# A change to a kernel

A Trainium2 kernel in raw Bass. Each change is traced through the code before it is run; then its result is given, and at the end why.

## The inputs

The reference program's inputs, by name, type and shape:

~~~text
x: float32 [1, 2048, 256]
ctx_768: float32 [1, 1601, 192]
mask_BxS2_bf1: bool [1, 1601]
L0_xattn_g_norm: float32 [256]
L0_xattn_null_kv: float32 [2, 64]
L0_xattn_Wq: float32 [256, 1024]
L0_xattn_Wkv: float32 [192, 2048]
L0_xattn_Wout: float32 [1024, 256]
L0_xattn_g_out: float32 [256]
L0_ffn_k0: bool [512, 1024]
L0_ffn_k1: bool [1024, 1024]
L0_ffn_k2: bool [1024, 256]
L0_ffn_s0: float32 []
L0_ffn_s1: float32 []
L0_ffn_s2: float32 []
~~~

## The kernel

This version passes the check below. Parts that the changes do not touch are left out, as marked.

~~~python
from contextlib import ExitStack
import concourse.bass as bass
from concourse import mybir
F32 = mybir.dt.float32
F32R = mybir.dt.float32r
U8 = mybir.dt.uint8
ALU = mybir.AluOpType
ACT = mybir.ActivationFunctionType
AX = mybir.AxisListType
P = 128
SEQ, DIM = 2048, 256
CTX, CDIM = 1601, 192
HEADS, HD = 16, 64
INNER = HEADS * HD
PAIRS = HEADS // 2
QT = SEQ // P
QB, QW = 4, 512
DC = DIM // P
KEYS = CTX + 1
KT = (KEYS + P - 1) // P
# ... lines 21 to 24 left out
KCH = KPAD // 4
MXW = 402
MXH = 2 * MXW
FF = 1024
FK = FF // P
EPS = 1e-5
SCALE = float(HD) ** -0.5
MASKED = -30000.0
STEPS = QB * KT
RING = 4
CREDIT = 4
assert STEPS % RING == 0 and 4 * MXW >= KEYS and 4 * MXW <= KPAD and KPAD % 4 == 0
L_STEPS = {qb: KT * (qb + 1) + 2 for qb in range(QB - 1)}
def plan_side(first, last):
    plan = {s: [] for s in range(STEPS + 1)}
    if not first:
        plan[2].append(("LP", QB - 1))
    for qb, s in L_STEPS.items():
# ... lines 43 to 48 stand in the diff
            plan[4 + c].append(("Q", c))
        busy = [x for s in L_STEPS.values() for x in (s, s + 1)]
        steps = [s for s in range(SA_FIRST, SA_LAST + 1) if s not in busy]
        halves = 4 * QT
        for i, s in enumerate(steps):
            for j in range(i * halves // len(steps), (i + 1) * halves // len(steps)):
                plan[s].append(("SA", j // (2 * QT), j % (2 * QT) // 2, j % 2))
        plan[31].append(("MX", 0))
        plan[50].append(("MX", 1))
    n = 0
    out = {}
    for s in range(STEPS + 1):
        out[s] = []
        for job in plan[s]:
            out[s].append((n, job))
            n += 1
    return out, n
def plan_head():
    values = iter([("V", h, part) for h in range(2 * KT) for part in range(2)])
    order = [("CT", i) for i in range(CT_N)] + [("K", c) for c in range(4)]
    order += [next(values) for _ in range(V_FIRST)]
    def queries(c):
        return [("XT", 2 * c), next(values), ("XT", 2 * c + 1), next(values), ("Q", c), next(values)]
    order += queries(0) + queries(1)
    n = 0
    for c in range(4):
        for g in range(2):
            for qt in range(4 * c, 4 * c + 4):
                for half in range(2):
                    if (c, g, qt, half) == (3, 1, 13, 1):
                        order.append(("MX", 0))
                    order.append(("SA", g, qt, half))
                    n += 1
                    if n % 7 in (0, 2, 4, 6):
                        order += [job for job in (next(values, None),) if job]
        if c + 2 < 4:
            order += queries(c + 2)
    order.append(("MX", 1))
    assert not list(values)
    out, n = [], 0
    for job in order:
        if job[0] in ("CT", "XT", "V"):
            out.append((None, job))
        else:
            out.append((n, job))
            n += 1
    return out, n
CT_N = (KT + 1) // 2
# ... lines 97 to 105 stand in the diff
assert SIDE_N % 2 == 0 and TOTAL_N % 2 == 0
def gpsimd_sums(g, s, last):
    if g == 0:
        return True
    return s % 3 == 0 if last else SA_FIRST <= s <= SA_LAST + 2 and s % 2 == 0
def plan_chain():
    roots, steps = [], []
    for k in range(8):
        if k < 4:
            roots.append(("A", k))
            steps.append(("A1", k))
        if 1 <= k < 5:
            roots.append(("B", k - 1))
            steps += [("B1", k - 1), ("B2", k - 1), ("B3", k - 1), ("B4", k - 1)]
        if 2 <= k < 6:
            steps.append(("C1", k - 2))
    return {r: n for n, r in enumerate(roots)}, {s: n + 1 for n, s in enumerate(steps)}
SQ, ORDER = plan_chain()
CHAIN_N = len(ORDER)
# ... lines 125 to 132 left out
def xattn_ffn_kernel(nc, x, ctx_in, mask, g_norm, null_kv, wq, wkv, wout, g_out, k0, k1, k2, s0, s1, s2, out):
    v_dram = nc.dram_tensor("v_scratch", [PAIRS, P, KT, P], F32, kind="Internal").ap()
    o_dram = nc.dram_tensor("o_scratch", [PAIRS, P, SEQ], F32, kind="Internal").ap()
    with ExitStack() as es:
        def psum(name, shape):
            return es.enter_context(nc.psum_tensor(name, shape, F32))
        def sem(name):
            return es.enter_context(nc.semaphore(name))
        start = (nc.sbuf_base + 63) // 64 * 64
        at = {"": start}
        def sb(name, shape, dt=F32, region=""):
            size = 1
            for n in shape[1:]:
                size *= n
            size = (size * (1 if dt == U8 else 4) + 63) // 64 * 64
            t = nc.alloc_sbuf_tensor_at(name, shape, dt, offset=at[region])
            at[region] += size
            return t
# ... lines 151 to 156 stand in the diff
        scol = sb("scol", [P, 3])
        s2x8 = sb("s2x8", [P, 1])
        mxh = sb("mxh", [P, 2, QT, 2])
        mx = sb("mx", [P, 2, QT])
        rowbuf = [sb(f"rowbuf{g}", [QT, P], F32R) for g in range(2)]
        wqp = [sb(f"wqp{u}", [P, DC, P]) for u in range(2)]
# ... lines 163 to 165 left out
        def operands(u):
            for g in range(2):
                qdup[u].append(sb(f"qdup{u}{g}", [P, SEQ], F32R))
                qrest[u].append(sb(f"qrest{u}{g}", [P, SEQ], F32R))
                khl[u].append(sb(f"khl{u}{g}", [P, KPAD], F32R))
                krest[u].append(sb(f"krest{u}{g}", [P, KPAD], F32R))
        at["tail0"] = at[""]
        operands(0)
        at["w02"] = at[""]
        xT = sb("xT", [P, DC, SEQ])
        at["head"] = at["tail1"] = at[""]
        operands(1)
# ... lines 178 to 183 stand in the diff
        oraw = [sb(f"oraw{r}", [P, QW]) for r in range(2)]
        rec = [sb(f"rec{r}", [P, QW]) for r in range(2)]
        onorm = [sb(f"onorm{r}", [P, QW]) for r in range(2)]
        end_all = at[""]
        assert end_all <= nc.sbuf_usable_end, end_all
        xs = sb("xs", [P, QT, DIM], region="head")
# ... lines 190 to 195 left out
        grow = sb("grow", [DC, P], region="head")
# ... lines 197 to 201 left out
        assert at["head"] <= end_operands1
        wo_sb = sb("wo_sb", [P, PAIRS, DIM], region="tail0")
        k0raw = sb("k0raw", [P, 2 * DC, FF], U8, region="tail0")
        k1raw = sb("k1raw", [P, FK, FF], U8, region="tail0")
        k2raw = sb("k2raw", [P, FK, DIM], U8, region="tail0")
        otb = sb("otb", [P, PAIRS, QW], region="tail0")
        xres = sb("xres", [P, QT, DIM], region="tail0")
        gout = sb("gout", [P, DIM], region="tail0")
        at["small"] = at["tail0"]
        end_operands0 = at["w02"]
        w0 = sb("w0", [P, DC, FF], F32R, region="w02")
        w2 = sb("w2", [P, FK, DIM], F32R, region="w02")
        assert at["w02"] <= at["tail1"]
        ysb = [sb(f"ysb{r}", [P, DIM], region="tail1") for r in range(2)]
        w1 = sb("w1", [P, FK, FF], F32R, region="tail1")
        yhi = sb("yhi", [P, DC, QW], F32R, region="tail1")
        ylo = sb("ylo", [P, DC, QW], F32R, region="tail1")
        h0hi = sb("h0hi", [P, FK, QW], F32R, region="tail1")
        h0lo = sb("h0lo", [P, FK, QW], F32R, region="tail1")
        h1hi = sb("h1hi", [P, FK, QW], F32R, region="tail1")
        h1lo = sb("h1lo", [P, FK, QW], F32R, region="tail1")
        hf = [sb(f"hf{r}", [P, QW], region="tail1") for r in range(2)]
        fT = [sb(f"fT{m}", [P, QW], region="tail1") for m in range(DC)]
        attn = [sb(f"attn{r}", [P, DIM], region="small") for r in range(2)]
        obuf = [sb(f"obuf{r}", [P, DIM], region="tail1") for r in range(2)]
        cst = [sb(f"cst{r}", [P, 2, 6], region="small") for r in range(2)]
# ... lines 228 to 233 stand in the diff
        ps_o = [psum(f"ps_o{r}", [P, 512]) for r in range(2)]
# ... lines 235 to 241 stand in the diff
        ld_gn, gT_made, gcol_made = sem("ld_gn"), sem("gT_made"), sem("gcol_made")
        ident_made = sem("ident_made")
        clear_ctx = sem("clear_ctx")
# ... lines 245 to 252 left out
        side_made = [sem(f"side_made{r}") for r in range(2)]
        side_free = [sem(f"side_free{r}") for r in range(2)]
# ... lines 255 to 262 left out
        pv_done = sem("pv_done")
        sum_done = [sem(f"sum_done{g}") for g in range(2)]
        o_copied = sem("o_copied")
        rec_made = sem("rec_made")
# ... lines 267 to 273 stand in the diff
        h_made, h_free = sem("h_made"), sem("h_free")
        split_step = sem("split_step")
        cv_made, csd_made = sem("cv_made"), sem("csd_made")
        cstep = sem("cstep")
        stood = sem("stood")
        y_made, yhi_made, y_split = sem("y_made"), sem("yhi_made"), sem("y_split")
# ... lines 280 to 283 left out
        def slot_of(j, pair):
            if pair is None:
                return j % 2, j // 2
            if isinstance(pair[0], int) and pair[0] == 0:
                j += HEAD_N
                return j % 2, j // 2
            j += BEFORE_1
            return j % 2, j // 2 + (pair[0] - 1) * (SIDE_N // 2)
        FIRST_PAIR, LAST_PAIR = (0, 0, 0), (PAIRS - 1, (PAIRS - 1) // 2, (PAIRS - 1) % 2)
        def after(pair):
            if pair is None:
# ... lines 295 to 297 left out
        def pair_loop(eng, body):
            body(FIRST_PAIR, PLAN_FIRST, True, False)
            with eng.Fori(0, PAIRS // 2 - 1) as it:
                body((2 * it + 1, it, 1), PLAN, False, False)
                body((2 * it + 2, it + 1, 0), PLAN, False, False)
            body(LAST_PAIR, PLAN_LAST, False, True)
        def turns_before(b):
            return 0 if isinstance(b, int) and b == 0 else 8 * b - 4
        def add_tile(eng, n, s, g):
            qb, kt = s // KT, s % KT
            a = acc[g][qb % 2][:, :]
            eng.wait_ge(p_made[g], 1 + STEPS * n + s + 1)
# ... lines 310 to 316 stand in the diff
            eng.dma_start(wkp0[u][:, :], wkv[0:P, bass.ds(c, P)]).then_inc(w_loaded[u], 16)
            eng.dma_start(wkp1[u][0:CDIM - P, :], wkv[P:CDIM, bass.ds(c, P)]).then_inc(w_loaded[u], 16)
        @block.sync
        def _(sp):
# ... lines 321 to 358 left out
            for _, job in HEAD:
# ... lines 360 to 365 left out
                elif job == ("K", 3):
                    copy_k(0, 0)
                elif job[0] == "Q":
                    copy_q(0, 0, slice(job[1] * QW, (job[1] + 1) * QW), job[1] + 1, q0_copied[job[1]])
                elif job == ("MX", 0):
                    sp.wait_ge(init, 11)
                    set_shift(0, 0, 0)
                elif job[0] == "MX":
                    set_shift(0, 0, 1)
            def load_ot(b):
                sp.dma_start(otb[:, :, :], o_dram[:, :, bass.ds(b * QW, QW)].rearrange("k p q -> p k q")).then_inc(ot_loaded, 16)
            def body(pair, plan, first, last):
# ... lines 378 to 382 left out
                if not last:
# ... lines 384 to 387 left out
                    if not first:
                        store_o(n - 1, QB - 1)
                        sp.wait_ge(pv_done, CREDIT + STEPS * n)
                    sp.dma_start(vp[nu][:, :, :], v_dram[nn]).then_inc(v_loaded, 16)
                    copy_q(nn, nu, slice(0, SEQ), 4, q_copied)
                else:
                    store_o(n - 1, QB - 1)
                    sp.wait_ge(pv_done, CREDIT + STEPS * n)
                    sp.dma_start(k0raw[:, :, :], k0.rearrange("(c p) n -> p c n", p=P)).then_inc(ld_raw, 16)
                    sp.dma_start(k2raw[:, :, :], k2.rearrange("(c p) n -> p c n", p=P)).then_inc(ld_raw, 16)
                    sp.dma_start(k1raw[:, :, :], k1.rearrange("(c p) n -> p c n", p=P)).then_inc(ld_raw, 16)
                    sp.dma_start(wo_sb[:, :, :], wout.rearrange("(c p) n -> p c n", p=P)).then_inc(ld_tail, 16)
                    sp.dma_start(xres[:, :, :], x[0].rearrange("(t p) d -> p t d", p=P)).then_inc(ld_tail, 16)
                    sp.dma_start(gout[:, :], g_out.unsqueeze(0).broadcast_to([P, DIM])).then_inc(ld_tail, 16)
# ... lines 402 to 407 left out
                if last:
                    sp.wait_ge(o_stored[0], 16 * 2 * PAIRS)
# ... lines 410 to 415 left out
            pair_loop(sp, body)
            def store_out(b):
                for t in range(4):
# ... lines 419 to 430 stand in the diff
            store_out(QB - 1)
            for r in range(2):
                sp.wait_ge(out_stored[r], 16 * (1 + 2 * QB))
        @block.gpsimd
        def _(gp):
            gp.memset(ctxA[:, NULL_TILE, :], 0.0).then_inc(clear_ctx, 1)
            gp.memset(mask8[:, :], 0).then_inc(clear_ctx, 1)
            gp.memset(ident[:, :], 0.0).then_inc(ident_made, 1)
            gp.wait_ge(ident_made, 1)
            gp.affine_select(out=ident[:, :], in_=ident[:, :], compare_op=ALU.not_equal, fill=1.0, base=0,
# ... lines 441 to 444 left out
            gp.wait_ge(clear_ctx, 2)
            gp.memset(wv1[CDIM - P:C1, :], 0.0).then_inc(init, 1)
            for u in range(2):
# ... lines 448 to 453 stand in the diff
            gp.affine_select(out=ctxA[:, NULL_TILE, CDIM + 1:CAUG], in_=ctxA[:, NULL_TILE, CDIM + 1:CAUG],
                             compare_op=ALU.not_equal, fill=1.0, base=-NULL_ROW, pattern=[[0, 1]],
                             channel_multiplier=1).then_inc(null_set, 1)
# ... lines 457 to 476 left out
            def body(pair, plan, first, last):
                n, half, u = pair
                def normalise(n, qb):
                    gp.wait_ge(rec_made, 4 * n + qb + 1)
                    gp.wait_ge(o_copied, 2 + 4 * n + qb + 1)
                    gp.wait_ge(o_stored[qb % 2], 16 * (1 + 2 * n + qb // 2))
                    gp.tensor_tensor(onorm[qb % 2][:, :], oraw[qb % 2][:, :], rec[qb % 2][:, :],
                                     ALU.mult).then_inc(norm_done, 1)
                for s in range(STEPS):
                    for g in range(2):
                        if s % KT and gpsimd_sums(g, s, last):
                            add_tile(gp, n, s, g)
                    if s == L_STEPS[0] - KT + 2 and not first:
                        normalise(n - 1, QB - 1)
# ... lines 491 to 496 stand in the diff
            gp.sem_inc(o_stored[0], 16)
            gp.sem_inc(o_stored[1], 16)
            gp.sem_inc(sum_done[0], CREDIT)
# ... lines 500 to 507 stand in the diff
            act.sem_inc(p_made[0], 1)
            act.sem_inc(p_made[1], 1)
            act.sem_inc(f_free, 3)
            def wait_side(j, pair):
                slot, before = slot_of(j, pair)
                act.wait_ge(side_made[slot], before + 1)
                return slot
            def side(j, job, pair):
                nxt, _, nu = after(pair)
                if job[0] == "K":
                    if job[1] == 0 and pair is not None:
# ... lines 519 to 521 left out
                    slot = wait_side(j, pair)
                    cols = slice(job[1] * KCH, (job[1] + 1) * KCH)
                    for g in range(2):
                        act.activation(khl[nu][g][hi_rows(g), cols], ps_side[slot][hi_rows(g), 0, 0:KCH],
                                       ACT.Copy).then_inc(k_hi, 1)
                elif job[0] == "Q":
                    slot = wait_side(j, pair)
                    cols = slice(job[1] * QW, (job[1] + 1) * QW)
                    for g in range(2):
                        act.activation(qdup[nu][g][hi_rows(g), cols], ps_side[slot][hi_rows(g), 0, :],
                                       ACT.Copy).then_inc(q_hi, 1)
                elif job[0] == "MX":
                    slot = wait_side(j, pair)
                    g = job[1]
                    act.wait_ge(shift_set, 32 * nxt)
                    act.activation(rowbuf[g][:, :], ps_side[slot][0:QT, 0, 0:P], ACT.Copy,
                                   scale=-1.0).then_inc(row_made[g], 1)
                    act.wait_ge(row_made[g], nxt + 1)
                    act.sem_inc(side_free[slot], 1)
            def evac_v(h):
# ... lines 542 to 545 left out
                act.activation(vsb[kt % 2][:, half * 512:(half + 1) * 512], ps_o[h % 2][:, :],
                               ACT.Copy).then_inc(vh_free, 1)
            roots = iter(range(4))
            def root():
                c = next(roots)
                act.wait_ge(ln_var, c + 1)
                act.activation(sd[:, 4 * c:4 * c + 4], mv[:, 4 * c:4 * c + 4, 1], ACT.Sqrt, scale=1.0 + EPS,
                               bias=eps2col[:, :]).then_inc(ln_sd, 1)
            act.wait_ge(init, 5)
            for n, job in HEAD:
                if job[0] == "CT":
# ... lines 557 to 560 left out
                    act.activation(cT0[:, cols], ps_s[i % 2][:, 0:tiles * P], ACT.Copy)
                    act.activation(cT1[:, cols], ps_s[i % 2][0:C1, 2 * P:(2 + tiles) * P], ACT.Copy).then_inc(tr_free, 1)
                    if i >= CT_N - 2:
                        root()
                elif job[0] == "XT":
# ... lines 566 to 568 left out
                    for c in range(DC):
                        copied = act.activation(xT[:, c, t * P:(t + 2) * P], ps_s[i % 2][:, c * 2 * P:(c + 1) * 2 * P],
                                                ACT.Copy, scale=gcol[:, c:c + 1])
                    copied.then_inc(tr_free, 1)
                elif job[0] == "V":
# ... lines 574 to 581 left out
            def body(pair, plan, first, last):
                n, half, u = pair
                def copy_o(n, qb):
                    act.wait_ge(pv_done, CREDIT + STEPS * n + KT * (qb + 1))
                    act.wait_ge(norm_done, 4 * n + qb + 1)
                    act.activation(oraw[qb % 2][:, :], ps_o[qb % 2][:, :], ACT.Copy).then_inc(o_copied, 1)
                for s in range(STEPS):
                    kt = s % KT
                    freed = consumed(s - RING) + CREDIT if s >= RING else consumed(STEPS + s - RING) + CREDIT - (KT - 1) * QB
                    for g in range(2):
                        act.wait_ge(s_made[g], STEPS * n + s + 1)
                        act.wait_ge(pv_done, STEPS * n + s + 1)
                        act.wait_ge(sum_done[g], (KT - 1) * QB * n + freed)
                        act.activation(prob[g][s % RING][:, :], ps_s[g][:, :], ACT.Exp,
                                       bias=keybias[:, kt:kt + 1], scale=SCALE).then_inc(p_made[g], 1)
                    for j, job in plan[s]:
# ... lines 598 to 600 left out
                    if s == 0 and not first:
                        copy_o(n - 1, QB - 1)
                if last:
# ... lines 604 to 628 stand in the diff
                act.activation(hf[j % 2][:, :], ps_f[j % 3], ACT.Relu, scale=scale).then_inc(h_made, 1)
                act.wait_ge(h_made, 16 * b + j + 1)
                act.sem_inc(f_free, 1)
            def tail(b, with_next):
                for m in range(8):
                    relu(b, m, scol[:, 0:1])
                for m in range(8):
                    if with_next:
                        chain(b + 1, m)
                    relu(b, 8 + m, scol[:, 1:2])
                for m in range(DC):
                    j = 16 + m
                    act.wait_ge(f_made, 18 * b + j + 1)
                    act.activation(fT[m][:, :], ps_f[j % 3], ACT.Copy, scale=s2x8[:, :]).then_inc(fT_made, 1)
                    act.wait_ge(fT_made, DC * b + m + 1)
                    act.sem_inc(f_free, 1)
            act.wait_ge(ld_g, 48)
            act.wait_ge(s2_made, 1)
# ... lines 647 to 650 left out
        def _(dve):
            dve.sem_inc(sum_done[1], CREDIT)
            dve.sem_inc(c_free, 2)
            dve.sem_inc(out_stored[0], 16)
            dve.sem_inc(out_stored[1], 16)
            dve.sem_inc(t_free, 2)
            dve.sem_inc(h_free, 2)
# ... lines 658 to 663 left out
            dve.tensor_scalar(ctxA[:, :, CDIM], m13[:, :], -1.0, 1.0, ALU.mult, ALU.add).then_inc(flag_made, 1)
            dve.tensor_tensor(keybias[:, :], m13[:, :], ctxA[:, :, CDIM + 1], ALU.add).then_inc(keybias_made, 1)
            dve.wait_ge(keybias_made, 1)
            dve.tensor_scalar(keybias[:, :], keybias[:, :], -1.0, -MASKED, ALU.add, ALU.mult).then_inc(keybias_made, 1)
            dve.wait_ge(gT_made, 1)
            dve.tensor_copy(gcol[:, :], ps_o[1][:, 0:DC]).then_inc(gcol_made, 1)
            dve.wait_ge(ld_ctx, 32)
            for i in range(CT_N):
                for kt in range(2 * i, min(2 * i + 2, KT)):
                    masked = dve.tensor_scalar(ctxA[:, kt, 0:CDIM], ctxA[:, kt, 0:CDIM], m13[:, kt:kt + 1], None, ALU.mult)
                masked.then_inc(ctx_masked, 1)
            def statistics(c):
                dve.wait_ge(ld_x[c], 16)
                for t in range(4 * c, 4 * c + 4):
                    dve.bn_stats(st[:, t, :], xs[:, t, :]).then_inc(ln_stats, 1)
                dve.wait_ge(ln_stats, 4 * (c + 1))
                for t in range(4 * c, 4 * c + 4):
                    got = dve.bn_aggr(mv[:, t, :], st[:, t, :])
                got.then_inc(ln_var, 1)
            def normalise(c):
# ... lines 684 to 687 left out
                for t in range(4 * c, 4 * c + 4):
                    dve.tensor_scalar(xs[:, t, :], xs[:, t, :], mv[:, t, 0:1], rs[:, t:t + 1],
                                      ALU.subtract, ALU.mult).then_inc(ln_out, 1)
            def side(j, job, pair):
                nxt, _, nu = after(pair)
                slot, before = slot_of(j, pair)
                if job[0] in "KQ":
                    c = job[1]
                    if job[0] == "K":
                        w, hi, whole, rest, lo_done = KCH, khl, k_hi, khl, k_lo
                    else:
                        w, hi, whole, rest, lo_done = QW, qdup, q_hi, qrest, q_lo
                    cols = slice(c * w, (c + 1) * w)
                    for g in range(2):
                        dve.wait_ge(whole, 8 * nxt + 2 * c + g + 1)
                        rows = lo_rows(g) if job[0] == "K" else hi_rows(g)
                        last = dve.tensor_tensor(rest[nu][g][rows, cols], ps_side[slot][hi_rows(g), 0, 0:w],
                                                 hi[nu][g][hi_rows(g), cols].bitcast(F32), ALU.subtract)
                        last.then_inc(lo_done, 1)
                    dve.wait_ge(lo_done, 8 * nxt + 2 * c + 2)
                    dve.sem_inc(side_free[slot], 1)
                elif job[0] == "SA":
                    _, g, qt, half = job
                    dve.wait_ge(side_made[slot], before + 1)
                    dve.reduce_max(mxh[:, g, qt, half:half + 1], ps_side[slot][:, :, 0:MXW], AX.XY).then_inc(side_free[slot], 1)
# ... lines 713 to 718 stand in the diff
                    dve.wait_ge(side_made[slot], before + 1)
                    dve.wait_ge(norm_done, block + 1)
                    dve.reciprocal(rec[qb % 2][:, :], ps_side[slot][:, 0, :]).then_inc(rec_made, 1)
                    dve.wait_ge(rec_made, block + 1)
                    dve.sem_inc(side_free[slot], 1)
# ... lines 724 to 727 left out
            beside_k = {0: lambda: statistics(2), 1: lambda: statistics(3), 2: lambda: normalise(2), 3: lambda: normalise(3)}
            for j, job in HEAD:
                if j is not None:
# ... lines 731 to 736 stand in the diff
                    for j, job in plan[s]:
# ... lines 738 to 743 stand in the diff
                        dve.tensor_tensor(w0[:, :, :], k0raw[:, 0:DC, :], k0raw[:, DC:2 * DC, :], ALU.subtract).then_inc(w_small_made, 1)
                        dve.tensor_scalar(w2[:, :, :], k2raw[:, :, :], 2.0, -1.0, ALU.mult, ALU.add).then_inc(w_small_made, 1)
# ... lines 746 to 768 stand in the diff
                    dve.sem_inc(stood, 1)
                    step(dve.bn_stats(cst[i % 2][:, 1, :], xr), ("B4", i))
                    dve.sem_inc(stood, 1)
# ... lines 772 to 778 stand in the diff
                        dve.wait_ge(t_made, turns_before(b) + i - 1)
# ... lines 780 to 797 stand in the diff
                dve.tensor_copy(hi[:, j % 8, :], hf[j % 2][:, :]).then_inc(split_step, 1)
                dve.wait_ge(split_step, 16 * b + j + 1)
# ... lines 800 to 811 stand in the diff
                    xr = xres[:, bass.ds(4 * b + t, 1), :].rearrange("p a d -> p (a d)")
# ... lines 813 to 818 stand in the diff
        @block.tensor
        def _(pe):
            pe.sem_inc(pv_done, CREDIT)
            pe.wait_ge(maskf_made, 1)
            pe.wait_ge(ident_made, 2)
            pe.transpose(ps_o[0][:, 0:KT], maskf[:, :], ident[0:KT, 0:KT]).then_inc(maskT_made, 1)
            pe.wait_ge(ld_gn, 16)
            pe.transpose(ps_o[1][:, 0:DC], grow[:, :], ident[0:DC, 0:DC]).then_inc(gT_made, 1)
# ... lines 827 to 840 left out
            def side(j, job, pair):
                nxt, nhalf, nu = after(pair)
                slot, before = slot_of(j, pair)
                if not (pair is None and before == 0):
                    pe.wait_ge(side_free[slot], before)
                ps = ps_side[slot]
                if job[0] == "K":
# ... lines 848 to 850 left out
                    pe.matmul(ps[:, 0, 0:KCH], wkp0[nu][:, :], cT0[:, cols], start=True, stop=False)
                    pe.matmul(ps[:, 0, 0:KCH], wkp1[nu][:, :], cT1[:, cols], start=False, stop=True).then_inc(side_made[slot], 1)
                elif job[0] == "Q":
                    if pair is None:
                        pe.wait_ge(tr_free, CT_N + 2 * job[1] + 2)
                    cols = slice(job[1] * QW, (job[1] + 1) * QW)
                    for c in range(DC):
                        last = pe.matmul(ps[:, 0, :], wqp[nu][:, c, :], xT[:, c, cols], start=(c == 0), stop=(c == DC - 1))
                    last.then_inc(side_made[slot], 1)
                elif job[0] == "SA":
                    _, g, qt, half = job
                    if pair is None and qt % 4 == 0 and half == 0:
                        pe.wait_ge(q0_copied[qt // 4], 32)
                    elif (g, qt, half) == (0, 0, 0):
                        pe.wait_ge(q_copied, 32 * nxt)
                    if (g, qt, half) == (0, 0, 0):
                        pe.wait_ge(k_lo, 8 * (nxt + 1))
                    for j in range(2):
# ... lines 869 to 874 stand in the diff
                    pe.wait_ge(mx_made, 2 * nxt + g + 1)
                    pe.transpose(ps[0:QT, 0, 0:P], mx[:, g, :], ident[:, :]).then_inc(side_made[slot], 1)
                else:
                    qb = job[1]
                    block = QB * (pair[0] - 1 if job[0] == "LP" else pair[0]) + qb
                    for g in range(2):
                        pe.wait_ge(sum_done[g], CREDIT + (KT - 1) * (block + 1))
                        last = pe.matmul(ps[g * HD:(g + 1) * HD, 0, :], ones[:, :], acc[g][qb % 2][:, :], start=True, stop=True)
                    last.then_inc(side_made[slot], 1)
            for n, job in HEAD:
                if job[0] == "CT":
# ... lines 886 to 891 left out
                    for k in range(min(2, KT - 2 * i)):
                        pe.transpose(ps_s[i % 2][:, k * P:(k + 1) * P], ctxA[:, 2 * i + k, 0:P], ident[:, :])
                        last = pe.transpose(ps_s[i % 2][0:C1, (2 + k) * P:(3 + k) * P], ctxA[:, 2 * i + k, P:CAUG], ident[:, :])
# ... lines 895 to 898 left out
                elif job[0] == "XT":
# ... lines 900 to 904 left out
                    for c in range(DC):
                        for k in range(2):
                            last = pe.transpose(ps_s[i % 2][:, (2 * c + k) * P:(2 * c + k + 1) * P],
                                                xs[:, t + k, c * P:(c + 1) * P], ident[:, :])
                    last.then_inc(tr_made, 1)
                elif job[0] == "V":
# ... lines 911 to 914 left out
            def values(n, u, s):
                qb, kt = s // KT, s % KT
                if kt == 0:
                    pe.wait_ge(o_copied, 4 * n + qb + 1)
                for g in range(2):
                    pe.wait_ge(p_made[g], 1 + STEPS * n + s + 1)
                    last = pe.matmul(ps_o[qb % 2][hi_rows(g), :], vp[u][:, kt, hi_rows(g)], prob[g][s % RING][:, :],
                                     start=(kt == 0), stop=(kt == KT - 1))
                last.then_inc(pv_done, 1)
            def body(pair, plan, first, last):
# ... lines 925 to 932 left out
                for s in range(STEPS):
                    qb, kt = s // KT, s % KT
                    qs, ks = slice(qb * QW, (qb + 1) * QW), slice(kt * P, (kt + 1) * P)
                    for g in range(2):
                        pe.wait_ge(p_made[g], 1 + STEPS * n + s)
# ... lines 938 to 940 left out
                    for j, job in plan[s]:
                        side(j, job, pair)
                    if s:
                        values(n, u, s - 1)
                    elif not first:
                        values(n - 1, 1 - u, STEPS - 1)
                    if s == 0:
                        pe.wait_ge(v_loaded, 16 * (n + 1))
# ... lines 949 to 1012 stand in the diff
_INS = ["x", "ctx_768", "mask_BxS2_bf1", "L0_xattn_g_norm", "L0_xattn_null_kv", "L0_xattn_Wq", "L0_xattn_Wkv",
        "L0_xattn_Wout", "L0_xattn_g_out", "L0_ffn_k0", "L0_ffn_k1", "L0_ffn_k2", "L0_ffn_s0", "L0_ffn_s1", "L0_ffn_s2"]
def kernel(**inputs):
# ... lines 1016 to 1020 left out
    for name in _INS:
# ... lines 1022 to 1025 left out
        args.append(nc.dram_tensor(f"in_{name}", a.shape, mybir.dt.from_np(a.dtype), kind="ExternalInput").ap())
    out = nc.dram_tensor("out", (1, SEQ, DIM), F32, kind="ExternalOutput").ap()
# ... lines 1028 to 1030 left out
~~~

## The check

Each version is built for the chip and then run in the instruction-level simulator with its race detector on. The run must end, and the outputs must be finite and agree with the reference within bounds. A version can fail by a data race, a semaphore race, a deadlock, NaN or inf, wrong values, a read of memory that it has not written, or a refusal by the build. The simulator fills memory that was never written with NaN and refuses most reads of bytes that still belong to an earlier tile. The race detector takes semaphore waits and drains, with what follows from them, as order. Queue order serves between TensorE's matmuls and transposes, except in the row-tile case below; on another engine it does not order a compute instruction's write after an earlier compute instruction's read, whatever the distance. It also counts as data races, when nothing orders them, two engines on one PSUM bank and 32-partition quadrant, reads included; two matmuls from different row tiles of one tiling mode into one bank and quadrant; and two Pool instructions in which different Q7 cores both read or both write the same 16 partitions, the cores being counted from each operand's start partition. A wait on an engine's compute instruction covers its earlier compute instructions. Most reads of SBUF or PSUM bytes last written under another tensor's name are refused, padding included.

## Change 1, to the kernel above

~~~diff
--- before.py
+++ after.py
@@ -43,6 +43,8 @@
         plan[s].append(("L", qb))
     if last:
         plan[STEPS].append(("L", QB - 1))
+        plan[C_STEP].append(("C", 0))
+        plan[C_STEP + 2].append(("C", 1))
     else:
         for c in range(4):
             plan[c].append(("K", c))
@@ -97,9 +99,11 @@
 XT_N = QT // 2
 V_FIRST = 7
 SA_FIRST, SA_LAST = 10, 47
+C_STEP = 30
 PLAN_FIRST, FIRST_N = plan_side(True, False)
 PLAN, SIDE_N = plan_side(False, False)
 PLAN_LAST, LAST_N = plan_side(False, True)
+C_JOBS = [n for jobs in PLAN_LAST.values() for n, job in jobs if job[0] == "C"]
 HEAD, HEAD_N = plan_head()
 BEFORE_1 = HEAD_N + FIRST_N
 TOTAL_N = BEFORE_1 + (PAIRS - 2) * SIDE_N + LAST_N
@@ -151,6 +155,7 @@
         ident = sb("ident", [P, P])
         ones = sb("ones", [P, HD])
         epscol = sb("epscol", [P, 1])
+        minus_half = sb("minus_half", [P, 4])
         eps2col = sb("eps2col", [P, 1])
         keybias = sb("keybias", [P, KT])
         gcol = sb("gcol", [P, DC])
@@ -178,6 +183,7 @@
         end_operands1 = at[""]
         cT0 = sb("cT0", [P, KPAD])
         cT1 = sb("cT1", [C1, KPAD])
+        at["vp0"] = at[""]
         vp = [sb(f"vp{u}", [P, KT, P]) for u in range(2)]
         prob = [[sb(f"prob{g}{r}", [P, QW]) for r in range(RING)] for g in range(2)]
         acc = [[sb(f"acc{g}{r}", [P, QW]) for r in range(2)] for g in range(2)]
@@ -228,6 +234,11 @@
         cmv = [sb(f"cmv{r}", [P, 2, 2], region="small") for r in range(2)]
         csd = [sb(f"csd{r}", [P, 2], region="small") for r in range(2)]
         crs = [sb(f"crs{r}", [P, 2], region="small") for r in range(2)]
+        y0 = sb("y0", [P, 4, DIM], region="vp0")
+        y0st = sb("y0st", [P, 4, 6], region="vp0")
+        y0mv = [sb(f"y0mv{r}", [P, 4, 2], region="vp0") for r in range(2)]
+        y0var = [sb(f"y0var{r}", [P, 4], region="vp0") for r in range(2)]
+        y0rs = [sb(f"y0rs{r}", [P, 4], region="vp0") for r in range(2)]
         assert at["tail1"] <= end_all, (at["tail1"], end_all)
         assert at["small"] <= end_operands0, (at["small"], end_operands0)
         ps_s = [psum(f"ps_s{g}", [P, 512]) for g in range(2)]
@@ -235,7 +246,7 @@
         ps_side = [psum(f"ps_side{r}", [P, 2, 512]) for r in range(2)]
         ps_c = ps_s
         ps_t = ps_o
-        ps_f = [ps_side[0][:, 0, :], ps_side[0][:, 1, :], ps_side[1][:, 0, :]]
+        ps_f = [ps_side[0][:, 0, :], ps_side[0][:, 1, :], ps_side[1][:, 1, :]]
         ld_ctx, ld_mask, ld_x, ld_g = sem("ld_ctx"), sem("ld_mask"), [sem(f"ld_x{c}") for c in range(4)], sem("ld_g")
         ld_wv, ld_null = sem("ld_wv"), sem("ld_null")
         init = sem("init")
@@ -267,7 +278,9 @@
         norm_done = sem("norm_done")
         o_stored = [sem(f"o_stored{r}") for r in range(2)]
         ld_tail, ld_raw, ot_loaded = sem("ld_tail"), sem("ld_raw"), sem("ot_loaded")
-        s2_made, w_small_made, w1_made = sem("s2_made"), sem("w_small_made"), [sem("w1_made_act"), sem("w1_made_gpsimd")]
+        s2_made, w_small_made, w1_made = sem("s2_made"), sem("w_small_made"), sem("w1_made")
+        y0_stats, y0_var, y0_root = sem("y0_stats"), sem("y0_var"), sem("y0_root")
+        y0_step, y0_made, half_made = sem("y0_step"), sem("y0_made"), sem("half_made")
         c_made, c_free = sem("c_made"), sem("c_free")
         t_made, t_free = sem("t_made"), sem("t_free")
         f_made, f_free = sem("f_made"), sem("f_free")
@@ -310,7 +323,6 @@
             eng.wait_ge(sum_done[g], CREDIT + (KT - 1) * (QB * n + qb) + kt - 1)
             so_far = prob[g][(s - 1) % RING][:, :] if kt == 1 else a
             eng.tensor_tensor(a, so_far, prob[g][s % RING][:, :], ALU.add).then_inc(sum_done[g], 1)
-        W1_ACT = 3
         def load_pair_weights(eng, n, u):
             c = n * P
             eng.dma_start(wqp[u][:, :, :], wq[:, bass.ds(c, P)].rearrange("(c p) n -> p c n", p=P)).then_inc(w_loaded[u], 16)
@@ -419,12 +431,12 @@
                     sp.wait_ge(res_made, 4 * b + t + 1)
                     sp.dma_start(out[0, bass.ds(b * QW + t * P, P), :], obuf[t % 2][:, :]).then_inc(out_stored[t % 2], 16)
             sp.wait_ge(o_stored[1], 16 * 2 * PAIRS)
-            sp.wait_ge(c_made, 4)
+            sp.wait_ge(y0_var, 2)
             load_ot(1)
             for r in range(2):
                 sp.wait_ge(o_stored[r], 16 * (1 + 2 * PAIRS))
             with sp.Fori(0, QB - 2) as b:
-                sp.wait_ge(c_made, 4 * b + 8)
+                sp.wait_ge(c_made, 4 * b + 4)
                 load_ot(b + 2)
                 store_out(b)
             store_out(QB - 2)
@@ -448,6 +460,7 @@
                 gp.memset(wkp1[u][CDIM - P:C1, :], 0.0).then_inc(init, 1)
             gp.wait_ge(init, 4)
             gp.memset(epscol[:, :], EPS)
+            gp.memset(minus_half[:, :], -0.5).then_inc(half_made, 1)
             gp.memset(eps2col[:, :], EPS * EPS).then_inc(init, 1)
             gp.memset(ctxA[:, 0:NULL_TILE, CDIM + 1:CAUG], 0.0).then_inc(null_set, 1)
             gp.wait_ge(clear_ctx, 1)
@@ -491,6 +504,13 @@
                     for qb, step in L_STEPS.items():
                         if s == step + 2:
                             normalise(n, qb)
+                    if last and s in (C_STEP + 4, C_STEP + 8):
+                        r = (s - C_STEP - 4) // 4
+                        gp.wait_ge(half_made, 1)
+                        gp.wait_ge(y0_var, 2 + r)
+                        gp.tensor_scalar(y0var[r][:, :], y0mv[r][:, :, 1], EPS, None, ALU.add).then_inc(y0_root, 1)
+                        gp.wait_ge(y0_root, 2 * r + 1)
+                        gp.tensor_tensor(y0rs[r][:, :], y0var[r][:, :], minus_half[:, :], ALU.pow).then_inc(y0_root, 1)
                 if last:
                     normalise(n, QB - 1)
             gp.sem_inc(norm_done, 2)
@@ -500,8 +520,8 @@
             pair_loop(gp, body)
             gp.wait_ge(ld_raw, 48)
             gp.wait_ge(pv_done, CREDIT + STEPS * PAIRS)
-            for k in range(W1_ACT, FK):
-                gp.tensor_scalar(w1[:, k, :], k1raw[:, k, :], 2.0, -1.0, ALU.mult, ALU.add).then_inc(w1_made[1], 1)
+            for k in range(FK):
+                gp.tensor_scalar(w1[:, k, :], k1raw[:, k, :], 2.0, -1.0, ALU.mult, ALU.add).then_inc(w1_made, 1)
         @block.scalar
         def _(act):
             act.sem_inc(o_copied, 2)
@@ -604,25 +624,22 @@
                     copy_o(n, QB - 1)
             act.wait_ge(keybias_made, 2)
             pair_loop(act, body)
-            act.wait_ge(ld_raw, 48)
-            act.wait_ge(pv_done, CREDIT + STEPS * PAIRS)
-            for k in range(W1_ACT):
-                act.activation(w1[:, k, :], k1raw[:, k, :], ACT.Copy, scale=2.0, bias=-1.0).then_inc(w1_made[0], 1)
             def sqrt(i, r, n):
                 act.wait_ge(cv_made, n + 1)
                 act.activation(csd[i % 2][:, r:r + 1], cmv[i % 2][:, r, 1:2], ACT.Sqrt, bias=epscol[:, :]).then_inc(csd_made, 1)
+            def round_y(b, t):
+                act.wait_ge(t_made, turns_before(b) + t + 1)
+                act.activation(yhi[:, :, t * P:(t + 1) * P], ps_t[t % 2][:, 0:DIM].rearrange("p (c q) -> p c q", c=DC),
+                               ACT.Copy).then_inc(yhi_made, 1)
             def chain(b, k):
                 if k < 4:
-                    sqrt(k, 0, 8 * b + SQ[("A", k)])
+                    sqrt(k, 0, 8 * (b - 1) + SQ[("A", k)])
                 if 1 <= k < 5:
-                    sqrt(k - 1, 1, 8 * b + SQ[("B", k - 1)])
+                    sqrt(k - 1, 1, 8 * (b - 1) + SQ[("B", k - 1)])
                 if 4 <= k < 8:
-                    t = k - 4
-                    act.wait_ge(t_made, turns_before(b) + t + 1)
-                    act.activation(yhi[:, :, t * P:(t + 1) * P], ps_t[t % 2][:, 0:DIM].rearrange("p (c q) -> p c q", c=DC),
-                                   ACT.Copy).then_inc(yhi_made, 1)
-            for k in range(8):
-                chain(0, k)
+                    round_y(b, k - 4)
+            for t in range(4):
+                round_y(0, t)
             def relu(b, j, scale):
                 act.wait_ge(f_made, 18 * b + j + 1)
                 act.wait_ge(h_free, 16 * b + j + 1)
@@ -713,6 +730,15 @@
                     if (qt, half) == (QT - 1, 1):
                         dve.wait_ge(side_free[slot], before + 1)
                         dve.reduce_max(mx[:, g, :], mxh[:, g, :, :], AX.X).then_inc(mx_made, 1)
+                elif job[0] == "C":
+                    dve.wait_ge(side_made[slot], before + 1)
+                    dve.wait_ge(pv_done, CREDIT + STEPS * (PAIRS - 1))
+                    for t in range(2 * job[1], 2 * job[1] + 2):
+                        dve.bn_stats(y0st[:, t, :], ps_side[slot][:, t % 2, 0:DIM]).then_inc(y0_stats, 1)
+                    dve.wait_ge(y0_stats, 2 * job[1] + 2)
+                    for t in range(2 * job[1], 2 * job[1] + 2):
+                        got = dve.bn_aggr(y0mv[0][:, t, :], y0st[:, t, :])
+                    got.then_inc(y0_var, 1)
                 elif job[0] in ("L", "LP"):
                     qb = job[1]
                     block = 4 * (pair[0] - 1 if job[0] == "LP" else pair[0]) + qb
@@ -731,6 +757,29 @@
                     side(j, job, None)
                     if job[0] == "K":
                         beside_k[job[1]]()
+            def attn_block_0():
+                dve.wait_ge(y0_root, 2)
+                dve.wait_ge(ld_tail, 48)
+                for i in range(2):
+                    slot, before = slot_of(C_JOBS[i], LAST_PAIR)
+                    for t in range(2 * i, 2 * i + 2):
+                        dve.tensor_scalar(y0[:, t, :], ps_side[slot][:, t % 2, 0:DIM], y0mv[0][:, t, 0:1], y0rs[0][:, t:t + 1],
+                                          ALU.subtract, ALU.mult).then_inc(y0_step, 1)
+                for i in range(2):
+                    slot, before = slot_of(C_JOBS[i], LAST_PAIR)
+                    dve.wait_ge(y0_step, 2 * i + 2)
+                    dve.sem_inc(side_free[slot], 1)
+                for t in range(4):
+                    dve.tensor_tensor(y0[:, t, :], y0[:, t, :], gout[:, :], ALU.mult).then_inc(y0_step, 1)
+                dve.wait_ge(y0_step, 8)
+                dve.tensor_tensor(xres[:, 0:4, :], xres[:, 0:4, :], y0[:, :, :], ALU.add).then_inc(y0_step, 1)
+                dve.wait_ge(y0_step, 9)
+                for t in range(4):
+                    dve.bn_stats(y0st[:, t, :], xres[:, t, :]).then_inc(y0_stats, 1)
+                dve.wait_ge(y0_stats, 8)
+                for t in range(4):
+                    got = dve.bn_aggr(y0mv[1][:, t, :], y0st[:, t, :])
+                got.then_inc(y0_var, 1)
             def body(pair, plan, first, last):
                 n, half, u = pair
                 for s in range(STEPS):
@@ -738,6 +787,13 @@
                         side(j, job, pair)
                     if s % KT and not gpsimd_sums(1, s, last):
                         add_tile(dve, n, s, 1)
+                    if last and s == C_STEP + 4:
+                        attn_block_0()
+                    if last and s == C_STEP + 8:
+                        dve.wait_ge(y0_root, 4)
+                        for t in range(4):
+                            dve.tensor_scalar(y0[:, t, :], xres[:, t, :], y0mv[1][:, t, 0:1], y0rs[1][:, t:t + 1],
+                                              ALU.subtract, ALU.mult).then_inc(y0_made, 1)
                     if last and s == 20:
                         dve.wait_ge(ld_raw, 48)
                         dve.wait_ge(ld_g, 48)
@@ -746,23 +802,23 @@
                         dve.tensor_scalar(s2x8[:, :], scol[:, 2:3], 8.0, None, ALU.mult).then_inc(s2_made, 1)
             pair_loop(dve, body)
             def chain(b, k):
-                base = CHAIN_N * b
+                base = CHAIN_N * (b - 1)
                 def step(instruction, key):
                     instruction.then_inc(cstep, 1)
                     dve.wait_ge(cstep, base + ORDER[key])
                 if k < 4:
                     i = k
-                    dve.wait_ge(c_made, 4 * b + i + 1)
+                    dve.wait_ge(c_made, 4 * (b - 1) + i + 1)
                     step(dve.bn_stats(cst[i % 2][:, 0, :], ps_c[i % 2][:, 0:DIM]), ("A1", i))
                     dve.sem_inc(stood, 1)
                     dve.bn_aggr(cmv[i % 2][:, 0, :], cst[i % 2][:, 0, :]).then_inc(cv_made, 1)
                 if 1 <= k < 5:
                     i = k - 1
-                    dve.wait_ge(csd_made, 8 * b + SQ[("A", i)] + 1)
+                    dve.wait_ge(csd_made, 8 * (b - 1) + SQ[("A", i)] + 1)
                     step(dve.reciprocal(crs[i % 2][:, 0:1], csd[i % 2][:, 0:1]), ("B1", i))
                     dve.tensor_scalar(attn[i % 2][:, :], ps_c[i % 2][:, 0:DIM], cmv[i % 2][:, 0, 0:1], crs[i % 2][:, 0:1],
                                       ALU.subtract, ALU.mult).then_inc(c_free, 1)
-                    dve.wait_ge(c_free, 2 + 4 * b + i + 1)
+                    dve.wait_ge(c_free, 2 + 4 * (b - 1) + i + 1)
                     step(dve.tensor_tensor(attn[i % 2][:, :], attn[i % 2][:, :], gout[:, :], ALU.mult), ("B2", i))
                     xr = xres[:, bass.ds(4 * b + i, 1), :].rearrange("p a d -> p (a d)")
                     step(dve.tensor_tensor(xr, xr, attn[i % 2][:, :], ALU.add), ("B3", i))
@@ -772,7 +828,7 @@
                     dve.bn_aggr(cmv[i % 2][:, 1, :], cst[i % 2][:, 1, :]).then_inc(cv_made, 1)
                 if 2 <= k < 6:
                     i = k - 2
-                    dve.wait_ge(csd_made, 8 * b + SQ[("B", i)] + 1)
+                    dve.wait_ge(csd_made, 8 * (b - 1) + SQ[("B", i)] + 1)
                     step(dve.reciprocal(crs[i % 2][:, 1:2], csd[i % 2][:, 1:2]), ("C1", i))
                     xr = xres[:, bass.ds(4 * b + i, 1), :].rearrange("p a d -> p (a d)")
                     if i >= 2:
@@ -780,18 +836,17 @@
                     dve.tensor_scalar(ysb[i % 2][:, :], xr, cmv[i % 2][:, 1, 0:1], crs[i % 2][:, 1:2],
                                       ALU.subtract, ALU.mult).then_inc(y_made, 1)
                 if 4 <= k < 8:
-                    t = k - 4
-                    dve.wait_ge(yhi_made, 4 * b + t + 1)
-                    dve.tensor_tensor(ylo[:, :, t * P:(t + 1) * P], ps_t[t % 2][:, 0:DIM].rearrange("p (c q) -> p c q", c=DC),
-                                      yhi[:, :, t * P:(t + 1) * P].bitcast(F32), ALU.subtract).then_inc(y_split, 1)
-                    dve.wait_ge(y_split, 4 * b + t + 1)
-                    dve.sem_inc(t_free, 1)
+                    rest_of_y(b, k - 4)
+            def rest_of_y(b, t):
+                dve.wait_ge(yhi_made, 4 * b + t + 1)
+                dve.tensor_tensor(ylo[:, :, t * P:(t + 1) * P], ps_t[t % 2][:, 0:DIM].rearrange("p (c q) -> p c q", c=DC),
+                                  yhi[:, :, t * P:(t + 1) * P].bitcast(F32), ALU.subtract).then_inc(y_split, 1)
+                dve.wait_ge(y_split, 4 * b + t + 1)
+                dve.sem_inc(t_free, 1)
             dve.wait_ge(pv_done, CREDIT + STEPS * PAIRS)
-            dve.wait_ge(ld_tail, 48)
-            chain(0, 0)
+            for i in range(4):
+                rest_of_y(0, i)
             side(*PLAN_LAST[STEPS][0], LAST_PAIR)
-            for k in range(1, 8):
-                chain(0, k)
             def split(b, j):
                 hi, lo = (h0hi, h0lo) if j < 8 else (h1hi, h1lo)
                 dve.wait_ge(h_made, 16 * b + j + 1)
@@ -800,12 +855,15 @@
                 dve.tensor_tensor(lo[:, j % 8, :], hf[j % 2][:, :], hi[:, j % 8, :].bitcast(F32),
                                   ALU.subtract).then_inc(h_free, 1)
             def tail(b, with_next):
-                for j in range(8):
+                for j in range(2, 8):
                     split(b, j)
                 for j in range(8):
                     if with_next:
                         chain(b + 1, j)
                     split(b, 8 + j)
+                if with_next:
+                    for j in range(2):
+                        split(b + 1, j)
                 for t in range(4):
                     dve.wait_ge(t_made, 8 * b + (8 if with_next else 4) + t + 1)
                     dve.wait_ge(out_stored[t % 2], 16 * (1 + 2 * b + t // 2))
@@ -813,6 +871,8 @@
                     dve.tensor_tensor(obuf[t % 2][:, :], ps_t[t % 2][:, 0:DIM], xr, ALU.add).then_inc(res_made, 1)
                     dve.wait_ge(res_made, 4 * b + t + 1)
                     dve.sem_inc(t_free, 1)
+            for j in range(2):
+                split(0, j)
             with dve.Fori(0, QB - 1) as b:
                 tail(b, True)
             tail(QB - 1, False)
@@ -869,6 +929,15 @@
                         cols = slice(half * MXH + j * MXW, half * MXH + (j + 1) * MXW)
                         last = pe.matmul(ps[:, j, 0:MXW], qdup[nu][g][:, qt * P:(qt + 1) * P], khl[nu][g][:, cols],
                                          start=True, stop=True)
+                    last.then_inc(side_made[slot], 1)
+                elif job[0] == "C":
+                    if job[1] == 0:
+                        pe.wait_ge(ot_loaded, 16)
+                        pe.wait_ge(ld_tail, 48)
+                    for t in range(2 * job[1], 2 * job[1] + 2):
+                        for k in range(PAIRS):
+                            last = pe.matmul(ps[:, t % 2, 0:DIM], otb[:, k, t * P:(t + 1) * P], wo_sb[:, k, :],
+                                             start=(k == 0), stop=(k == PAIRS - 1))
                     last.then_inc(side_made[slot], 1)
                 elif job[0] == "MX":
                     g = job[1]
@@ -949,64 +1018,67 @@
                 if last:
                     values(n, u, STEPS - 1)
             pair_loop(pe, body)
-            pe.wait_ge(ld_tail, 48)
             def project_out(b, t):
                 if t == 0:
                     pe.wait_ge(ot_loaded, 16 * (b + 1))
-                pe.wait_ge(c_free, 4 * b + t + 1)
+                pe.wait_ge(c_free, 4 * (b - 1) + t + 1)
                 for k in range(PAIRS):
                     last = pe.matmul(ps_c[t % 2][:, 0:DIM], otb[:, k, t * P:(t + 1) * P], wo_sb[:, k, :],
                                      start=(k == 0), stop=(k == PAIRS - 1))
                 last.then_inc(c_made, 1)
-            def turn_y(b, t):
-                pe.wait_ge(y_made, 4 * b + t + 1)
+            def turn_y(b, t, tile):
                 pe.wait_ge(t_free, turns_before(b) + t + 1)
                 for c in range(DC):
-                    last = pe.transpose(ps_t[t % 2][:, c * P:(c + 1) * P], ysb[t % 2][:, c * P:(c + 1) * P], ident[:, :])
+                    last = pe.transpose(ps_t[t % 2][:, c * P:(c + 1) * P], tile[:, c * P:(c + 1) * P], ident[:, :])
                 last.then_inc(t_made, 1)
             def chain(b, k):
                 if k < 4:
                     project_out(b, k)
                 else:
-                    turn_y(b, k - 4)
-            chain(0, 0)
+                    t = k - 4
+                    pe.wait_ge(y_made, 4 * (b - 1) + t + 1)
+                    turn_y(b, t, ysb[t % 2])
             side(*PLAN_LAST[STEPS][0], LAST_PAIR)
-            for k in range(1, 4):
-                chain(0, k)
-            pe.wait_ge(o_copied, 2 + 4 * PAIRS)
-            for k in range(4, 8):
-                chain(0, k)
-            for r in range(2):
-                pe.wait_ge(side_free[r], TOTAL_N // 2)
+            pe.wait_ge(y0_made, 4)
+            for t in range(4):
+                if t < 2:
+                    pe.wait_ge(o_copied, 2 + 4 * PAIRS - 1 + t)
+                turn_y(0, t, y0[:, t, :])
+            pe.wait_ge(side_free[0], TOTAL_N // 2)
+            pe.wait_ge(side_free[1], TOTAL_N // 2 - 1)
             pe.wait_ge(w_small_made, 2)
-            def layer(b, j, weights, m, hi, lo, depth):
+            def layer(b, j, weights, m, hi, lo, depth, inputs_split=None):
                 pe.wait_ge(f_free, 18 * b + j + 1)
                 for k in range(depth):
+                    if inputs_split is not None:
+                        pe.wait_ge(h_free, 2 + inputs_split + k + 1)
                     for part in (hi, lo):
                         last = pe.matmul(ps_f[j % 3], weights[:, k, m * P:(m + 1) * P], part[:, k, :],
                                          start=(k == 0 and part is hi), stop=(k == depth - 1 and part is lo))
                 last.then_inc(f_made, 1)
+            def first_tiles(b):
+                pe.wait_ge(y_split, 4 * b + 4)
+                for m in range(2):
+                    layer(b, m, w0, m, yhi, ylo, DC)
             def tail(b, with_next):
-                pe.wait_ge(y_split, 4 * b + 4)
-                for m in range(8):
+                for m in range(2, 8):
                     layer(b, m, w0, m, yhi, ylo, DC)
-                pe.wait_ge(w1_made[0], W1_ACT)
-                pe.wait_ge(w1_made[1], FK - W1_ACT)
+                pe.wait_ge(w1_made, FK)
                 for m in range(8):
                     if with_next:
                         chain(b + 1, m)
-                    if m == 0:
-                        pe.wait_ge(h_free, 2 + 16 * b + 8)
-                    layer(b, 8 + m, w1, m, h0hi, h0lo, FK)
-                pe.wait_ge(h_free, 2 + 16 * b + 16)
+                    layer(b, 8 + m, w1, m, h0hi, h0lo, FK, 16 * b if m == 0 else None)
                 for m in range(DC):
-                    layer(b, 16 + m, w2, m, h1hi, h1lo, FK)
+                    layer(b, 16 + m, w2, m, h1hi, h1lo, FK, 16 * b + 8 if m == 0 else None)
+                if with_next:
+                    first_tiles(b + 1)
                 pe.wait_ge(fT_made, DC * (b + 1))
                 for t in range(4):
                     pe.wait_ge(t_free, 8 * b + (8 if with_next else 4) + t + 1)
                     for c in range(DC):
                         last = pe.transpose(ps_t[t % 2][:, c * P:(c + 1) * P], fT[c][:, t * P:(t + 1) * P], ident[:, :])
                     last.then_inc(t_made, 1)
+            first_tiles(0)
             with pe.Fori(0, QB - 1) as b:
                 tail(b, True)
             tail(QB - 1, False)
~~~

### Trace

1. Hunks in order.
 - `plan_side`: jobs `("C",0)` at step 30 and `("C",1)` at step 32 of the last pair; `C_JOBS` collects their numbers.
 - `minus_half` [P,4], and region `vp0` over `vp[0]`, holding `y0`, `y0st`, `y0mv`, `y0var`, `y0rs`.
 - `ps_f[2]` moves to `ps_side[1][:, 1, :]`.
 - `w1_made` becomes one semaphore; six are added.
 - SP: `load_ot(1)` waits `y0_var` 2; the loop waits `c_made` 4b+4.
 - GpSimd: memset of `minus_half`; at steps 34 and 38 an add and a `pow`; all eight `w1` slices.
 - ScalarE: the `w1` share and its `pv_done` wait go; `round_y` replaces block 0's chain.
 - VectorE: C statistics, `attn_block_0`, `y0` normalisation at step 38, chain counters shifted to b-1, splits 0 and 1 moved ahead.
 - TensorE: C matmuls, `turn_y(0, ...)` from `y0`, `first_tiles`, per-k `h_free` waits.

2. Numbering. STEPS = 52, KT = 13, `L_STEPS` = 15, 28, 41. FIRST_N = 3+4+4+64+2 = 77, SIDE_N = 78, HEAD_N = 74, BEFORE_1 = 151. The last plan is LP 0, L0 1, L1 2, C0 3, C1 4, L2 5, L3 6, so LAST_N = 7 and TOTAL_N = 151+468+7 = 626, even. C0 has 151+3 = 154: slot 0, before 77+234 = 311. C1: slot 1, before 311. L2: slot 0, before 312. L3: slot 1, before 312. Each slot ends at 313.

3. Are C's PSUM banks free and released? TensorE's `side` waits `side_free[slot]` 311, so L0 and L1 are out. Each job writes both banks of its slot by `t % 2`, one accumulation group per bank. VectorE reads them in `bn_stats`, then in the `y0` subtraction, and only after `dve.wait_ge(y0_step, 2 * i + 2)` increments `side_free`. L2 and L3 wait 312. `"C" in "KQ"` is false, and the printed part of ScalarE's `side` has no branch for C.

4. Can the C matmuls start? C0 needs `ot_loaded` 16 and `ld_tail` 48. SP waits `o_stored[0]` 256 in the last pair, which is credit plus 15 stores, thus pair 7's query block 0; GpSimd normalises that at step 17. The lines around the first `load_ot(0)` are left out. The printed wait needs nothing later than block 0, so no cycle shows. Even a preceding store of block 1 would need only GpSimd's step 30, and TensorE's visible order puts the step's side jobs after lines 938-940.

5. Do GpSimd and VectorE wait on each other? At s = 34 GpSimd does its adds, then waits `y0_var` 2, which VectorE gives at step 32. VectorE at 34 does its add (kt = 8; GpSimd's add at 33 comes before), then waits `y0_root` 2. At 36 GpSimd's group-1 add needs VectorE's 35, after `attn_block_0`, which needs only the first two roots. At 38 GpSimd waits `y0_var` 3, already given at 34, and VectorE waits `y0_root` 4 after its own add at 38. No cycle. TensorE's L2 at step 41 finds slot 0 freed at 34.

6. Does the `vp0` overlay clash? `vp[0]` is 13*128*4 = 6656 B. `y0` 4096, `y0st` padded 128, six padded 64 B tiles 384: 4608 B, inside. The last pair has u = 1. The final read of `vp[0]` is pair 6's step 51, and `dve.wait_ge(pv_done, CREDIT + STEPS * (PAIRS - 1))` covers it before the first write. GpSimd's writes follow through `y0_var`. No load for a further pair exists (`if not last`).

7. Same-engine hazards on VectorE. `bn_aggr` waits `y0_stats` 2, then 4, then 8. The second round of `bn_stats` rewrites `y0st` after the aggregations, ordered by `y0_var` 2 -> GpSimd -> `y0_root` 2. The `gout` multiply waits `y0_step` 4, the residual add 8, the statistics 9. Rewriting `y0` at step 38 follows waits on `y0_step` 9. All inputs start at partition 0, so no quadrant difference arises.

8. GpSimd operands: all SBUF. `y0mv[r][:, :, 1]` has both `bn_aggr` results for every t written. `minus_half` is waited through `half_made`, and `y0var` through `y0_root` 2r+1. The operands share one start partition, so the Q7 cores match. The Trainium skill does not say whether this engine takes `pow`; that stays a residual risk.

9. Does `tail1` overwrite `y0` early? With KPAD = KT*P, operands1 is 59392 B and `cT0`, `cT1` add 13312, so `vp0` begins at 72704 from `tail1`. `h0lo` covers 59392 to 75776, `h1hi` onward to 92160. So `h0lo` slices 6 and 7 overlap `y0`. They are written after `h_made`, thus after `f_made` of layers that TensorE issues after all four `turn_y(0, ...)`; the skill's PSUM page states MATMULs complete in program order. It closes.

10. Other overlaps now reached sooner: `hf[0]` sits on `acc[1][1]` and `hf[1]` on `oraw[0]`. TensorE reads `acc[1][1]` in L3, issued before `first_tiles`. GpSimd reads `oraw[0]` at step 43; L3 waits `sum_done[0]` for GpSimd's step 51 add, which covers it. `fT` and `obuf` sit on `oraw[1]` and `rec`, read by GpSimd's last normalise. Layers 8 onward wait `w1_made` 8, later on GpSimd than that normalise.

11. ScalarE lost its `pv_done` wait. Could `yhi` overwrite live operands1? `round_y(0,0)` waits `t_made` 1, from a transpose issued after all scores and values. VectorE still waits the full `pv_done` before `ylo`.

12. `ps_o` reuse: `turn_y(0,0)` waits `o_copied` 33, credit 2 plus block 30, the last on `ps_o[0]`; t = 1 waits 34. t = 2 waits `t_free` 3, from `rest_of_y(0, 0)`. `copy_o` of block 31 needs `norm_done` 32, i.e. blocks to 29, so it does not need L3. VectorE may do L3 after `rest_of_y`.

13. Is `side_free[1]` at 312 too early? L3 occupies `ps_side[1]` bank 0, while `ps_f[2]` is bank 1, used last by C1. The PSUM page names bank and quadrant as the collision unit; the banks differ. `side_free[0]` is awaited in full, 313.

14. Shifted counters. Block 1: `c_free` t+1 against credit 2, `c_made` from 1, `cv_made`/`csd_made` base 0, `y_made` t+1. `yhi_made`, `y_split`, `t_made` still count block 0: `turns_before(1)` = 4, out turns from 9. `load_ot(2)` waits `c_made` 4, the end of block 1; at b = 1, 8. `load_ot(1)` after `y0_var` 2 follows both C jobs' completion. The first block-1 write of `ps_s` follows `values` of step 51, which waits the last `p_made` of both groups.

15. Tail reordering. `layer(b+1, 0)` waits `f_free` 18b+19, credit 3 plus 16 frees, met by relu 15; layer 1 needs one `fT` copy. `split(b+1, 0)` needs relu (b+1, 0), which ScalarE runs after the `fT` copies without VectorE. It overwrites `h0hi[0]` only after `first_tiles`, which TensorE issues after layers 8 to 17. `h_free` 2+16b+k+1 means split k done; k = 7 gives the old 2+16b+8, and layer 16's k = 7 the old 2+16b+16. `first_tiles(3)` comes from b = 2, and the last tail starts at m = 2 and j = 2. `yhi` is rewritten only after layers 0 to 7.

16. Weighing. No fault found. The riskiest new access is `y0` in `vp[0]`'s bytes, closed by the `pv_done` wait in VectorE's C branch. Residual doubt: `pow` on GpSimd and the unprinted SP order before C0. Forecast: it passes.

Verdict before the run: it passes the check (chance of passing: 83 in 100).

### Result

The version passed the check.

## Why change 1 passed

A near version read memory that it had not written, or went out of bounds:

~~~text
RuntimeError: Attempt to read data for sbuf tensor cmv1_150 (id: 107) accessed memory that's potentially conflicting with
  - krest01_75 (line 152, 
~~~

From that version to this one:

~~~diff
--- before.py
+++ after.py
@@ -628,4 +628,8 @@
                 act.wait_ge(cv_made, n + 1)
                 act.activation(csd[i % 2][:, r:r + 1], cmv[i % 2][:, r, 1:2], ACT.Sqrt, bias=epscol[:, :]).then_inc(csd_made, 1)
+            def round_y(b, t):
+                act.wait_ge(t_made, turns_before(b) + t + 1)
+                act.activation(yhi[:, :, t * P:(t + 1) * P], ps_t[t % 2][:, 0:DIM].rearrange("p (c q) -> p c q", c=DC),
+                               ACT.Copy).then_inc(yhi_made, 1)
             def chain(b, k):
                 if k < 4:
@@ -634,10 +638,7 @@
                     sqrt(k - 1, 1, 8 * (b - 1) + SQ[("B", k - 1)])
                 if 4 <= k < 8:
-                    t = k - 4
-                    act.wait_ge(t_made, turns_before(b) + t + 1)
-                    act.activation(yhi[:, :, t * P:(t + 1) * P], ps_t[t % 2][:, 0:DIM].rearrange("p (c q) -> p c q", c=DC),
-                                   ACT.Copy).then_inc(yhi_made, 1)
-            for k in range(4, 8):
-                chain(0, k)
+                    round_y(b, k - 4)
+            for t in range(4):
+                round_y(0, t)
             def relu(b, j, scale):
                 act.wait_ge(f_made, 18 * b + j + 1)
~~~

The weak place is block 0 on ScalarE. The deferred chain numbers its waits from block 1, as in `sqrt(k - 1, 1, 8 * (b - 1) + SQ[("B", k - 1)])`, and block 0's statistics now go to `y0mv`.

The near version still ran `for k in range(4, 8): chain(0, k)`. At k = 4 the branch `1 <= k < 5` holds, so `sqrt(3, 1, ...)` runs. `SQ[("B", 3)]` is 7, so n = -8 + 7 = -1, and `act.wait_ge(cv_made, n + 1)` asks for 0 and passes at once.

The activation then reads `cmv[1][:, 1, 1:2]`. VectorE first writes `cmv[1]` in chain(1, ...), which comes later. `cmv` lies in region "small", which follows `tail0` over the first operand set, so those bytes still belong to `krest01`. The message names `cmv1` and `krest01`, which pins the pair.

The passing code has `for t in range(4): round_y(0, t)`: only the `t_made` wait and the `yhi` copy, with no root. VectorE's `rest_of_y(0, i)` does the same on its side. The refusal by tile name comes from the check's rule and the message. By the code, the stray root would also add one to `csd_made`, putting VectorE's later waits one early (not run).

The trace in hindsight. The forecast rests on steps 2 to 15, which close the new accesses one by one. The near version's danger is met only in passing: step 1 has "`round_y` replaces block 0's chain" and step 14 gives "`cv_made`/`csd_made` base 0", but no step says that a chain call with b = 0 would wait for `cv_made` 0 and read an unwritten `cmv`.

Step 4 left the lines around the first `load_ot(0)` open, and step 8 left `pow` on GpSimd open. The pass settles both for the build and the simulator, not for the chip. Step 9's byte sums use KPAD = KT*P, whose definition is left out.

To carry over. When one block leaves a shared loop and its counters are rebased by one block, check each helper that the block still calls on each engine: a wait target of 0 no longer holds anything back, and side branches may read tiles that nothing has yet written.
